# Warm-up matmuls on the tensor engine while the first rows load, fed from a pre-filled part of the operand ring

A Trainium2 kernel in raw Bass, reviewed for correctness before it was run.

## The reference

~~~python
import numpy as np
import jax
import jax.numpy as jnp
def _softmax(x, axis=-1):
    return jax.nn.softmax(x, axis=axis)
def _gelu(x):
    return jax.nn.gelu(x, approximate=True)
def _silu(x):
    return jax.nn.silu(x)
def _sigmoid(x):
    return jax.nn.sigmoid(x)
def _layernorm(x, axis=-1, eps=1e-05):
    m = jnp.mean(x, axis=axis, keepdims=True)
    v = jnp.var(x, axis=axis, keepdims=True)
    return (x - m) / jnp.sqrt(v + eps)
def _scatter_add(tgt, idx, src, axis=0):
    return tgt.at[idx].add(src)
def _segment_sum(src, seg, n):
    return jax.ops.segment_sum(src, seg, n)
kernel_name = 'mk_adj_preln_d1_adj_r2_f6f162'
def setup_inputs(seed: int=0):
    np.random.seed(seed)
    _w = jnp.asarray
    def _rec_inputs():
        import jax
        import jax.numpy as jnp
        _gk = jax.random.key(seed)
        x = 7.22e-05 + 1 * jax.random.normal(jax.random.fold_in(_gk, 1), (1354, 512), jnp.float32)
        _a = jax.random.bernoulli(jax.random.fold_in(_gk, 2), 0.00295421, (1354, 1354))
        _a = jnp.logical_or(_a, jnp.swapaxes(_a, -1, -2))
        _a = jnp.logical_or(_a, jnp.eye(1354, dtype=bool))
        _af = _a.astype(jnp.float32)
        _d = jnp.maximum(_af.sum(-1), 1.0) ** (-0.5)
        _af = _af * _d[..., :, None] * _d[..., None, :]
        adj = _af
        return (x, adj)
    x, adj = _rec_inputs()
    def _L0_gnn_setup():
        import jax, jax.numpy as jnp
        import numpy as np
        N = 4096
        D = 512
        def adjacent_mat(adj):
            adj = adj + jnp.eye(adj.shape[0], dtype=adj.dtype)
            deg = jnp.sum(adj, axis=1)
            dinv = jnp.where(deg > 0, deg ** (-0.5), 0.0).astype(adj.dtype)
            return dinv[:, None] * adj * dinv[None, :]
        key = jax.random.key(seed)
        k1, k2 = jax.random.split(key)
        x = jax.random.normal(k1, (N, D), dtype=jnp.float32)
        Coefficient2 = 1e-08 * jnp.ones((N, N), dtype=jnp.float32)
        A = jax.random.uniform(k2, (N, N), dtype=jnp.float32)
        return {'x': x, 'Coefficient2': Coefficient2, 'A': A}
    _L0_gnn_all = _L0_gnn_setup()
    _L0_gnn_in = {k: v for k, v in _L0_gnn_all.items() if k in ()}
    del _L0_gnn_all
    return {'x': x, 'adj': adj}
def reference(x, adj):
    import jax
    import jax.numpy as jnp
    def _L0_gnn_ref(x, Coefficient2, A):
        import jax, jax.numpy as jnp
        import numpy as np
        N = 4096
        D = 512
        def adjacent_mat(adj):
            adj = adj + jnp.eye(adj.shape[0], dtype=adj.dtype)
            deg = jnp.sum(adj, axis=1)
            dinv = jnp.where(deg > 0, deg ** (-0.5), 0.0).astype(adj.dtype)
            return dinv[:, None] * adj * dinv[None, :]
        A_c = jax.lax.stop_gradient(A)
        adj = adjacent_mat((A_c + A_c.T) * 0.5)
        y = Coefficient2 @ adj
        y = y @ x
        return y
    h = jnp.maximum(_layernorm(x, axis=-1), 0.0)
    x = x + _L0_gnn_ref(h, adj, adj)
    return x
_drawn_inputs = setup_inputs
def setup_inputs(seed=0):
    import zlib
    import numpy as np
    out = dict(_drawn_inputs(seed))
    spreads = {}
    factors = {}
    for name, (base, spread) in spreads.items():
        noise = np.random.default_rng([zlib.crc32(name.encode()), seed]).standard_normal(out[name].shape)
        drawn = base * np.exp(spread * noise) if base else spread * noise
        out[name] = jnp.asarray(drawn.astype(out[name].dtype))
    for name, factor in factors.items():
        out[name] = (out[name] * factor).astype(out[name].dtype)
    return out
~~~

## The kernel before

This version passed the check below.

~~~python
import concourse.bass as bass
from concourse import mybir
from contextlib import ExitStack
P = 128
def graph_layer(nc: bass.Bass, x: bass.AP, A: bass.AP, AT_in: bass.AP, out: bass.AP):
    f32 = mybir.dt.float32
    f32r = mybir.dt.float32r
    ALU = mybir.AluOpType
    ACT = mybir.ActivationFunctionType
    N, D = out.shape
    NB = -(-N // P)
    FULL = NB - 1
    TAIL = N - FULL * P
    DUP = P - TAIL
    MIX = 3 * TAIL - P
    YROWS = A.shape[0] - NB * P
    X, Y = FULL, NB
    T64 = 64
    LO = 8
    LOC = LO * P
    HIC = N - LOC
    SECOND = [*range(LO, NB - 2), NB - 1, NB - 2]
    AROWS = 6
    XBUFS = 3
    SLOTS = 3
    EPS = 1e-5
    TINY = 1.1754943508222875e-38
    FIRST_CUTS = ((0, 512), (512, LOC), (LOC, N))
    def rows_of(b):
        return YROWS if b == Y else P
    def cols_of(i):
        return TAIL if i == NB - 1 else P
    ctx = ExitStack()
    with ctx:
        def sb(name, shape, dt):
            return ctx.enter_context(nc.sbuf_tensor(name, shape, dt))
        def sem(name):
            return ctx.enter_context(nc.semaphore(name))
        def next_offset():
            return -(-nc.sbuf_base // 32) * 32
        def at(name, shape, dt, offset):
            return nc.alloc_sbuf_tensor_at(name, shape, dt, offset=offset)
        z_at = next_offset()
        sb("zone_z", [P, NB * 2 * D], f32)
        g_at = next_offset()
        sb("zone_g", [P, NB * 2 * D], f32)
        S = at("S", [P, AROWS, N], f32, z_at)
        x_at = z_at + -(-AROWS * N * 4 // 32) * 32
        x_in = at("x_in", [P, XBUFS, D], f32, x_at)
        xr = at("xr", [P, XBUFS, D], f32, x_at + XBUFS * D * 4)
        z = at("z", [P, NB, 2, D], f32r, z_at)
        g = at("g", [P, NB, 2, D], f32r, g_at)
        x_res = at("x_res", [P, NB, D], f32, g_at)
        y_out = at("y_out", [P, NB, D], f32, g_at + NB * D * 4)
        AT = sb("AT", [P, NB + 1, N], f32)
        S_hi = sb("S_hi", [P, NB + 1, HIC], f32)
        ring = sb("ring", [P, SLOTS, 2, NB * P], f32r)
        rest_tail = sb("rest_tail", [P, D], f32r)
        eye2 = sb("eye2", [P, P], f32)
        eye2_x = sb("eye2_x", [P, TAIL], f32)
        eye2_y = sb("eye2_y", [P, TAIL], f32)
        minus_rests = sb("minus_rests", [P, 1], f32)
        dup_rows = sb("dup_rows", [P, 1], f32)
        head_sign = sb("head_sign", [P, 1], f32)
        neg_half = sb("neg_half", [P, 2], f32)
        x_sum = sb("x_sum", [P, NB + 1], f32)
        minus_mean = sb("minus_mean", [P, NB + 1], f32)
        squares = sb("squares", [P, NB + 1], f32)
        part_sums = sb("part_sums", [P, 3], f32)
        row_sum = sb("row_sum", [P, NB + 1], f32)
        base = sb("base", [P, NB + 1, 2], f32)
        power = sb("power", [P, NB + 1, 2], f32)
        d_scale = sb("d_scale", [P, NB + 1], f32)
        g_scale = sb("g_scale", [P, NB + 1], f32)
        bank = [ctx.enter_context(nc.psum_tensor(f"bank{b}", [P, D], f32)) for b in range(8)]
        load_first = [sem(f"load_first{j}") for j in range(len(FIRST_CUTS))]
        load_row = [sem(f"load_row{b}") for b in range(1, NB + 1)]
        load_x = [sem(f"load_x{b}") for b in range(NB + 1)]
        res_done = sem("res_done")
        tail_z_done = sem("tail_z_done")
        out_done = sem("out_done")
        zeroed = sem("zeroed")
        eye_ready = sem("eye_ready")
        tail_eyes_ready = sem("tail_eyes_ready")
        masks_set = sem("masks_set")
        masks_ready = sem("masks_ready")
        diag_added = sem("diag_added")
        row_summed = sem("row_summed")
        row_total = sem("row_total")
        degree_ready = sem("degree_ready")
        x_summed = sem("x_summed")
        mean_ready = sem("mean_ready")
        squares_ready = sem("squares_ready")
        var_ready = sem("var_ready")
        power_ready = sem("power_ready")
        d_ready = sem("d_ready")
        scale_ready = sem("scale_ready")
        xr_ready = sem("xr_ready")
        g_head = sem("g_head")
        g_scaled = sem("g_scaled")
        g_ready = sem("g_ready")
        hi_copied = sem("hi_copied")
        heads = sem("heads")
        rests = sem("rests")
        chunk_used = sem("chunk_used")
        bank_done = sem("bank_done")
        z_head = sem("z_head")
        drained = sem("drained")
        C_SECOND = FULL + 1
        C_THIRD = C_SECOND + len(SECOND)
        NCHUNKS = C_THIRD + NB
        def wait_slot(engine, c):
            before = c - SLOTS
            if before == FULL:
                engine.wait_ge(bank_done, LO)
            elif before >= 0:
                engine.wait_ge(chunk_used, before + 1 if before < FULL else before)
        def column(c):
            if c < C_THIRD:
                i = SECOND[c - C_SECOND]
                return S_hi, (i - LO) * P, cols_of(i)
            return AT, (c - C_THIRD) * P, cols_of(c - C_THIRD)
        block = ctx.enter_context(nc.Block())
        @block.sync
        def _(sp):
            def fetch_x(b):
                r = rows_of(b)
                if b >= XBUFS:
                    sp.wait_ge(xr_ready, b - XBUFS + 1)
                sp.dma_start(x_in[0:r, b % XBUFS, :], x[b * P:b * P + r, :]).then_inc(load_x[b], 16)
            fetch_x(0)
            for j, (c0, c1) in enumerate(FIRST_CUTS):
                sp.dma_start(AT[:, 0, c0:c1], AT_in[0:P, c0:c1]).then_inc(load_first[j], 16)
                sp.dma_start(S[:, 0, c0:c1], A[0:P, c0:c1]).then_inc(load_first[j], 16)
            for b in range(1, NB + 1):
                r = rows_of(b)
                fetch_x(b)
                sp.dma_start(AT[0:r, b, :], AT_in[b * P:b * P + r, :]).then_inc(load_row[b - 1], 16)
                if b >= AROWS:
                    sp.wait_ge(rests, b - AROWS + 1)
                    sp.wait_ge(hi_copied, b - AROWS + 1)
                sp.dma_start(S[0:r, b % AROWS, :], A[b * P:b * P + r, :]).then_inc(load_row[b - 1], 16)
            sp.wait_ge(drained, LO + SECOND.index(NB - 1) + 1)
            sp.dma_start(z[TAIL:P, X, 0, :].bitcast(f32), rest_tail[0:DUP, :].bitcast(f32)).then_inc(tail_z_done, 16)
            sp.dma_start(z[TAIL:MIX, X, 1, :].bitcast(f32),
                         rest_tail[DUP:TAIL, :].bitcast(f32)).then_inc(tail_z_done, 16)
            sp.wait_ge(chunk_used, C_THIRD - 1)
            sp.dma_start(x_res[:, 0:FULL, :], x[0:FULL * P, :].rearrange("(k p) d -> p k d", p=P)
                         ).then_inc(res_done, 16)
            sp.dma_start(x_res[:, FULL, :], x[FULL * P:NB * P, :]).then_inc(res_done, 16)
            for m in range(FULL):
                sp.wait_ge(drained, NB + m + 1)
                sp.dma_start(out[m * P:(m + 1) * P, :], y_out[:, m, :]).then_inc(out_done, 16)
            sp.wait_ge(drained, 2 * NB)
            for p0, p1 in ((0, T64), (T64, TAIL)):
                sp.dma_start(out[FULL * P + p0:FULL * P + p1, :], y_out[p0:p1, FULL, :]).then_inc(out_done, 16)
            sp.wait_ge(out_done, (NB + 1) * 16)
        @block.gpsimd
        def _(pool):
            nc.gpsimd.memset(eye2[:], 0.0).then_inc(zeroed, 1)
            nc.gpsimd.memset(neg_half[:], -0.5)
            pool.wait_ge(zeroed, 1)
            nc.gpsimd.affine_select(out=eye2[:], in_=eye2[:], compare_op=ALU.not_equal, fill=2.0, base=0,
                                    pattern=[[-1, P]], channel_multiplier=1).then_inc(eye_ready, 1)
            def add_diagonal(b):
                r = rows_of(b)
                if b == 0:
                    pool.wait_ge(eye_ready, 1)
                    pool.wait_ge(load_first[0], 32)
                else:
                    pool.wait_ge(load_row[b - 1], 32)
                if b < FULL:
                    blocks, eye = S[:, b % AROWS, b * P:(b + 1) * P], eye2[:, :]
                else:
                    pool.wait_ge(tail_eyes_ready, 4)
                    blocks, eye = S[0:r, b % AROWS, FULL * P:N], (eye2_x if b == X else eye2_y)[0:r, :]
                nc.gpsimd.tensor_tensor(blocks, blocks, eye, ALU.add).then_inc(diag_added, 1)
            def powers(b):
                r = rows_of(b)
                pool.wait_ge(squares_ready, b + 1)
                nc.gpsimd.tensor_scalar(base[0:r, b, 0:1], squares[0:r, b:b + 1], 1.0 / D, EPS,
                                        ALU.mult, ALU.add).then_inc(var_ready, 1)
                pool.wait_ge(var_ready, b + 1)
                pool.wait_ge(degree_ready, b + 1)
                nc.gpsimd.tensor_tensor(power[0:r, b, :], base[0:r, b, :], neg_half[0:r, :],
                                        ALU.pow).then_inc(power_ready, 1)
            def tail_masks():
                nc.gpsimd.memset(eye2_x[:], 0.0).then_inc(masks_set, 1)
                nc.gpsimd.memset(eye2_y[:], 0.0).then_inc(masks_set, 1)
                nc.gpsimd.memset(minus_rests[:], -1.0).then_inc(masks_set, 1)
                nc.gpsimd.memset(dup_rows[:], 1.0).then_inc(masks_set, 1)
                nc.gpsimd.memset(head_sign[:], -1.0).then_inc(masks_set, 1)
                pool.wait_ge(masks_set, 5)
                nc.gpsimd.affine_select(out=eye2_x[:], in_=eye2_x[:], compare_op=ALU.not_equal, fill=2.0, base=0,
                                        pattern=[[-1, TAIL]], channel_multiplier=1).then_inc(tail_eyes_ready, 1)
                nc.gpsimd.affine_select(out=eye2_y[:], in_=eye2_y[:], compare_op=ALU.not_equal, fill=2.0, base=0,
                                        pattern=[[-1, TAIL]], channel_multiplier=1).then_inc(tail_eyes_ready, 1)
                nc.gpsimd.affine_select(out=minus_rests[:], in_=minus_rests[:], compare_op=ALU.is_gt, fill=0.0,
                                        base=TAIL, pattern=[[0, 1]], channel_multiplier=-1).then_inc(masks_ready, 1)
                nc.gpsimd.affine_select(out=dup_rows[:], in_=dup_rows[:], compare_op=ALU.is_ge, fill=0.0,
                                        base=-TAIL, pattern=[[0, 1]], channel_multiplier=1).then_inc(masks_ready, 1)
                nc.gpsimd.affine_select(out=head_sign[:], in_=head_sign[:], compare_op=ALU.is_ge, fill=1.0,
                                        base=-TAIL, pattern=[[0, 1]], channel_multiplier=1).then_inc(masks_ready, 1)
                pool.wait_ge(tail_eyes_ready, 2)
                nc.gpsimd.affine_select(out=eye2_x[:], in_=eye2_x[:], compare_op=ALU.not_equal, fill=2.0, base=-TAIL,
                                        pattern=[[-1, TAIL]], channel_multiplier=1).then_inc(tail_eyes_ready, 1)
                nc.gpsimd.affine_select(out=eye2_y[:, DUP:TAIL], in_=eye2_y[:, DUP:TAIL], compare_op=ALU.not_equal,
                                        fill=2.0, base=-TAIL, pattern=[[-1, TAIL - DUP]],
                                        channel_multiplier=1).then_inc(tail_eyes_ready, 1)
            add_diagonal(0)
            powers(0)
            add_diagonal(1)
            powers(1)
            add_diagonal(2)
            tail_masks()
            for b in range(2, NB + 1):
                if b + 1 <= NB:
                    add_diagonal(b + 1)
                powers(b)
        @block.scalar
        def _(act):
            def x_moments(b):
                r = rows_of(b)
                if b >= XBUFS:
                    act.wait_ge(g_ready, b - XBUFS + 1)
                act.wait_ge(load_x[b], 16)
                nc.scalar.activation(xr[0:r, b % XBUFS, :], x_in[0:r, b % XBUFS, :], ACT.Copy,
                                     accum_out=x_sum[0:r, b:b + 1]).then_inc(x_summed, 1)
                act.wait_ge(x_summed, b + 1)
                nc.scalar.mul(minus_mean[0:r, b:b + 1], x_sum[0:r, b:b + 1], -1.0 / D).then_inc(mean_ready, 1)
            def x_centre(b):
                r = rows_of(b)
                act.wait_ge(mean_ready, b + 1)
                nc.scalar.activation(xr[0:r, b % XBUFS, :], x_in[0:r, b % XBUFS, :], ACT.Square,
                                     bias=minus_mean[0:r, b:b + 1],
                                     accum_out=squares[0:r, b:b + 1]).then_inc(squares_ready, 1)
                act.wait_ge(squares_ready, b + 1)
                nc.scalar.activation(xr[0:r, b % XBUFS, :], x_in[0:r, b % XBUFS, :], ACT.Relu,
                                     bias=minus_mean[0:r, b:b + 1]).then_inc(xr_ready, 1)
            def head_row(k):
                wait_slot(act, k)
                act.wait_ge(row_summed, k + 3)
                nc.scalar.copy(ring[:, k % SLOTS, 0, 0:LOC], S[:, k % AROWS, 0:LOC]).then_inc(heads, 1)
            def copy_hi(b):
                r = rows_of(b)
                act.wait_ge(row_summed, b + 3)
                nc.scalar.copy(S_hi[0:r, b, :], S[0:r, b % AROWS, LOC:N]).then_inc(hi_copied, 1)
            def scale_g(b):
                r = rows_of(b)
                act.wait_ge(scale_ready, b + 1)
                act.wait_ge(xr_ready, b + 1)
                nc.scalar.activation(g[0:r, min(b, FULL), b - min(b, FULL), :], xr[0:r, b % XBUFS, :], ACT.Copy,
                                     scale=g_scale[0:r, b:b + 1]).then_inc(g_head, 1)
            def head_column(c):
                source, c0, cols = column(c)
                wait_slot(act, c)
                v = ring[:, c % SLOTS, 0, :].rearrange("p (k c) -> p k c", c=P)
                nc.scalar.copy(v[:, :, 0:cols], source[:, 0:NB, c0:c0 + cols]).then_inc(heads, 1)
            def z_evac(i, src):
                r = cols_of(i)
                for part in (0,) if i < FULL else (0, 1):
                    nc.scalar.activation(z[0:r, i, part, :], src[0:r, :], ACT.Copy,
                                         scale=d_scale[0:r, i:i + 1]).then_inc(z_head, 1)
            x_moments(0)
            x_centre(0)
            head_row(0)
            scale_g(0)
            copy_hi(0)
            x_moments(1)
            x_centre(1)
            for n in range(1, FULL):
                head_row(n)
                copy_hi(n)
                x_moments(n + 1)
                scale_g(n)
                x_centre(n + 1)
            head_row(X)
            copy_hi(X)
            x_moments(Y)
            x_centre(Y)
            scale_g(X)
            copy_hi(Y)
            scale_g(Y)
            act.wait_ge(hi_copied, NB + 1)
            head_column(C_SECOND)
            head_column(C_SECOND + 1)
            act.wait_ge(rests, FULL + 1)
            act.wait_ge(g_ready, NB + 1)
            for i in range(LO):
                act.wait_ge(bank_done, i + 1)
                z_evac(i, bank[i])
            head_column(C_SECOND + 2)
            for s, i in enumerate(SECOND):
                act.wait_ge(chunk_used, C_SECOND + s)
                z_evac(i, bank[s])
                head_column(C_THIRD + s)
            for m in range(len(SECOND), NB):
                head_column(C_THIRD + m)
        @block.vector
        def _(dve):
            def add_first_rows():
                for j, (c0, c1) in enumerate(FIRST_CUTS):
                    dve.wait_ge(load_first[j], 32)
                    if j == 0:
                        dve.wait_ge(diag_added, 1)
                    nc.vector.scalar_tensor_tensor(out=S[:, 0, c0:c1], in0=S[:, 0, c0:c1], scalar=1.0,
                                                   in1=AT[:, 0, c0:c1], op0=ALU.mult, op1=ALU.add,
                                                   accum_out=part_sums[:, j:j + 1]).then_inc(row_summed, 1)
                dve.wait_ge(row_summed, 3)
                nc.vector.reduce_sum(row_sum[:, 0:1], part_sums[:, :], mybir.AxisListType.X).then_inc(row_total, 1)
                dve.wait_ge(row_total, 1)
            def add_rows(b):
                r = rows_of(b)
                dve.wait_ge(load_row[b - 1], 32)
                dve.wait_ge(diag_added, b + 1)
                nc.vector.scalar_tensor_tensor(out=S[0:r, b % AROWS, :], in0=S[0:r, b % AROWS, :], scalar=1.0,
                                               in1=AT[0:r, b, :], op0=ALU.mult, op1=ALU.add,
                                               accum_out=row_sum[0:r, b:b + 1]).then_inc(row_summed, 1)
                dve.wait_ge(row_summed, b + 3)
            def degree(b):
                r = rows_of(b)
                nc.vector.tensor_scalar(base[0:r, b, 1:2], row_sum[0:r, b:b + 1], 0.5, TINY,
                                        ALU.mult, ALU.max).then_inc(degree_ready, 1)
            def scales(b):
                r = rows_of(b)
                dve.wait_ge(power_ready, b + 1)
                nc.vector.scalar_tensor_tensor(out=d_scale[0:r, b:b + 1], in0=row_sum[0:r, b:b + 1], scalar=0.0,
                                               in1=power[0:r, b, 1:2], op0=ALU.is_gt, op1=ALU.mult
                                               ).then_inc(d_ready, 1)
                dve.wait_ge(d_ready, b + 1)
                nc.vector.tensor_scalar(g_scale[0:r, b:b + 1], d_scale[0:r, b:b + 1], 0.5, power[0:r, b, 0:1],
                                        ALU.mult, ALU.mult).then_inc(scale_ready, 1)
            def rest_row(k):
                dve.wait_ge(heads, k + 1)
                nc.vector.tensor_tensor(ring[:, k % SLOTS, 1, 0:LOC], S[:, k % AROWS, 0:LOC],
                                        ring[:, k % SLOTS, 0, 0:LOC].bitcast(f32), ALU.subtract).then_inc(rests, 1)
            def mixed_tail(dst, head, source):
                return nc.vector.scalar_tensor_tensor(out=dst, in0=head, scalar=minus_rests[0:MIX, :], in1=source,
                                                      op0=ALU.mult, op1=ALU.add)
            def rest_tail_row():
                dve.wait_ge(heads, X + 1)
                dve.wait_ge(masks_ready, 3)
                mixed_tail(ring[0:MIX, X % SLOTS, 1, 0:LOC], ring[0:MIX, X % SLOTS, 0, 0:LOC].bitcast(f32),
                           S[0:MIX, Y % AROWS, 0:LOC]).then_inc(rests, 1)
            def rest_g(b):
                dve.wait_ge(g_head, b + 1)
                nc.vector.scalar_tensor_tensor(out=g[:, b, 1, :], in0=xr[:, b % XBUFS, :],
                                               scalar=g_scale[:, b:b + 1], in1=g[:, b, 0, :].bitcast(f32),
                                               op0=ALU.mult, op1=ALU.subtract).then_inc(g_ready, 1)
            def tail_g(b):
                r = rows_of(b)
                part = b - X
                dve.wait_ge(g_head, b + 1)
                dve.wait_ge(scale_ready, b + 1)
                nc.vector.tensor_scalar(xr[0:r, b % XBUFS, :], xr[0:r, b % XBUFS, :], g_scale[0:r, b:b + 1],
                                        dup_rows[0:r, :], ALU.mult, ALU.mult).then_inc(g_scaled, 1)
                dve.wait_ge(g_scaled, part + 1)
                nc.vector.scalar_tensor_tensor(out=g[0:r, FULL, part, :], in0=g[0:r, FULL, part, :].bitcast(f32),
                                               scalar=head_sign[0:r, :], in1=xr[0:r, b % XBUFS, :],
                                               op0=ALU.mult, op1=ALU.add).then_inc(g_ready, 1)
            def rest_column(c):
                source, c0, cols = column(c)
                dve.wait_ge(heads, c + 1)
                v = ring[:, c % SLOTS, :, :].rearrange("p t (k c) -> p t k c", c=P)
                nc.vector.tensor_tensor(v[:, 1, 0:FULL, 0:cols], source[:, 0:FULL, c0:c0 + cols],
                                        v[:, 0, 0:FULL, 0:cols].bitcast(f32), ALU.subtract)
                mixed_tail(v[0:MIX, 1, FULL, 0:cols], v[0:MIX, 0, FULL, 0:cols].bitcast(f32),
                           source[0:MIX, Y, c0:c0 + cols]).then_inc(rests, 1)
            def z_rest(i, src, so_far):
                r = cols_of(i)
                dst = z[0:r, i, 1, :] if i < FULL else rest_tail[0:r, :]
                dve.wait_ge(z_head, so_far)
                nc.vector.scalar_tensor_tensor(out=dst, in0=src[0:r, :], scalar=d_scale[0:r, i:i + 1],
                                               in1=z[0:r, i, 0, :].bitcast(f32), op0=ALU.mult,
                                               op1=ALU.subtract).then_inc(drained, 1)
            def result(m):
                r = cols_of(m)
                dve.wait_ge(chunk_used, C_THIRD + m)
                nc.vector.tensor_tensor(y_out[0:r, m, :], bank[(3 + m) % 8][0:r, :], x_res[0:r, m, :],
                                        ALU.add).then_inc(drained, 1)
            add_first_rows()
            degree(0)
            rest_row(0)
            scales(0)
            rest_g(0)
            for n in range(1, FULL):
                add_rows(n)
                degree(n)
                if n > 1:
                    rest_g(n - 1)
                rest_row(n)
                scales(n)
            add_rows(X)
            degree(X)
            rest_g(FULL - 1)
            add_rows(Y)
            degree(Y)
            rest_tail_row()
            scales(X)
            scales(Y)
            tail_g(X)
            tail_g(Y)
            dve.wait_ge(hi_copied, NB + 1)
            rest_column(C_SECOND)
            rest_column(C_SECOND + 1)
            for i in range(LO):
                z_rest(i, bank[i], i + 1)
            rest_column(C_SECOND + 2)
            so_far = LO
            for s, i in enumerate(SECOND):
                so_far += 1 if i < FULL else 2
                z_rest(i, bank[s], so_far)
                rest_column(C_THIRD + s)
            dve.wait_ge(res_done, 32)
            for m in range(NB):
                result(m)
                if m + len(SECOND) < NB:
                    rest_column(C_THIRD + m + len(SECOND))
        @block.tensor
        def _(pe):
            def product(dst, c, at_col, m, rhs, r, parts, first, final):
                stationary = ring[0:r, c % SLOTS, parts[0], at_col:at_col + m]
                return nc.tensor.matmul(dst, stationary, rhs[0:r, parts[1], :], start=first, stop=final)
            def step(k):
                pe.wait_ge(heads, k + 1)
                pe.wait_ge(g_head, k + 1)
                for parts in ((0, 0), (1, 0), (0, 1)):
                    if parts == (1, 0):
                        pe.wait_ge(rests, k + 1)
                    if parts == (0, 1):
                        pe.wait_ge(g_ready, k + 1)
                    for i in range(LO):
                        last = product(bank[i][:, :], k, i * P, P, g[:, k], P, parts, k == 0 and parts == (0, 0),
                                       False)
                last.then_inc(chunk_used, 1)
            def tail_step():
                pe.wait_ge(rests, X + 1)
                pe.wait_ge(g_ready, NB + 1)
                for i in range(LO):
                    product(bank[i][:, :], X, i * P, P, g[:, FULL], P, (0, 0), False, False)
                    product(bank[i][:, :], X, i * P, P, g[:, FULL], MIX, (1, 1), False, True).then_inc(bank_done, 1)
            def output(c, dst, m, operand, order):
                pe.wait_ge(rests, c + 1)
                for at_k, k in enumerate(order):
                    if c == C_THIRD and k == LO:
                        pe.wait_ge(drained, LO + 1)
                    if c == C_THIRD and k == FULL - 1:
                        pe.wait_ge(drained, NB)
                    if c == C_THIRD and k == FULL:
                        pe.wait_ge(tail_z_done, 32)
                    ways = ((0, 0), (0, 1), (1, 0)) if k < FULL else ((0, 0), (1, 1))
                    for parts in ways:
                        last = product(dst, c, k * P, m, operand[:, k], MIX if parts == (1, 1) else P, parts,
                                       at_k == 0 and parts == (0, 0), at_k == NB - 1 and parts == ways[-1])
                last.then_inc(chunk_used, 1)
            for k in range(FULL):
                step(k)
            tail_step()
            for s, i in enumerate(SECOND):
                pe.wait_ge(drained, s + 1)
                output(C_SECOND + s, bank[s][0:cols_of(i), :], cols_of(i), g, range(NB))
            pe.wait_ge(drained, LO)
            for m in range(NB):
                if m + 4 > LO:
                    pe.wait_ge(drained, m + 4)
                order = [*range(FULL - 1), FULL, FULL - 1] if m == 0 else range(NB)
                output(C_THIRD + m, bank[(3 + m) % 8][0:cols_of(m), :], cols_of(m), z, order)
def kernel(x, adj):
    import numpy as np
    import concourse.bacc as bacc
    from concourse.bass_utils import run_bass_kernel_spmd
    nc = bacc.Bacc("TRN2", target_bir_lowering=False, num_devices=1)
    x = np.ascontiguousarray(x)
    adj = np.ascontiguousarray(adj)
    n = x.shape[0]
    full = n // P * P
    tail = n - full
    order = np.concatenate([np.arange(n), full + np.arange(P - tail), full + np.arange(tail),
                            full + np.arange(P - tail, tail)])
    def blocks(a):
        return np.ascontiguousarray(np.pad(a[order], ((0, -len(order) % 32), (0, 0))))
    arrays, args = {}, []
    for name, a in (("x", blocks(x)), ("adj", blocks(adj)), ("adj_t", blocks(adj.T))):
        arrays[f"in_{name}_dram"] = a
        args.append(nc.dram_tensor(f"in_{name}_dram", a.shape, mybir.dt.from_np(a.dtype), kind="ExternalInput").ap())
    args.append(nc.dram_tensor("out_dram", x.shape, mybir.dt.float32, kind="ExternalOutput").ap())
    graph_layer(nc, *args)
    r = run_bass_kernel_spmd(nc, [arrays], core_ids=[0])
    return r.results[0]["out_dram"]
~~~

## The change

The tensor engine's clock starts at half rate and rises only after a few microseconds of sustained matmul work. While the first row blocks are still loading, this version has VectorE fill 640 columns of the last ring slot with ones. TensorE then runs 26 throwaway 128x128x512 float32r matmuls from that slot into the last of the eight accumulation banks. The real products should then start at the full clock, and `step(0)` restarts that bank with `start=True`, so the throwaway sums vanish.

~~~diff
--- before.py
+++ after.py
@@ -22,8 +22,9 @@
     SECOND = [*range(LO, NB - 2), NB - 1, NB - 2]
     AROWS = 6
     XBUFS = 3
     SLOTS = 3
+    WARM = 26
     EPS = 1e-5
     TINY = 1.1754943508222875e-38
     FIRST_CUTS = ((0, 512), (512, LOC), (LOC, N))
     def rows_of(b):
@@ -78,8 +79,9 @@
         load_x = [sem(f"load_x{b}") for b in range(NB + 1)]
         res_done = sem("res_done")
         tail_z_done = sem("tail_z_done")
         out_done = sem("out_done")
+        warm_ready = sem("warm_ready")
         zeroed = sem("zeroed")
         eye_ready = sem("eye_ready")
         tail_eyes_ready = sem("tail_eyes_ready")
         masks_set = sem("masks_set")
@@ -377,8 +379,9 @@
                 r = cols_of(m)
                 dve.wait_ge(chunk_used, C_THIRD + m)
                 nc.vector.tensor_tensor(y_out[0:r, m, :], bank[(3 + m) % 8][0:r, :], x_res[0:r, m, :],
                                         ALU.add).then_inc(drained, 1)
+            nc.vector.memset(ring[:, SLOTS - 1, 0, 0:P + D].bitcast(f32), 1.0).then_inc(warm_ready, 1)
             add_first_rows()
             degree(0)
             rest_row(0)
             scales(0)
@@ -452,8 +455,12 @@
                     for parts in ways:
                         last = product(dst, c, k * P, m, operand[:, k], MIX if parts == (1, 1) else P, parts,
                                        at_k == 0 and parts == (0, 0), at_k == NB - 1 and parts == ways[-1])
                 last.then_inc(chunk_used, 1)
+            pe.wait_ge(warm_ready, 1)
+            for _ in range(WARM):
+                nc.tensor.matmul(bank[LO - 1][:, :], ring[:, SLOTS - 1, 0, 0:P], ring[:, SLOTS - 1, 0, P:P + D],
+                                 start=True, stop=True)
             for k in range(FULL):
                 step(k)
             tail_step()
             for s, i in enumerate(SECOND):
~~~

## The check

The check is the build for the chip, then a run in the instruction-level simulator with its race detector on. The run must end, and the outputs must be finite and agree with the reference within bounds. The ways it can end:

A. it passes
B. a data race: two accesses to the same memory (SBUF, PSUM or DRAM) that nothing orders, a PSUM bank conflict among them
C. a semaphore race: a wait that different increments can meet, or an increment or clear that is not ordered with a wait and can change what the wait sees
D. deadlock or hang: instructions wait on each other for ever, whether the build finds the cycle, the simulator stops, or the run times out
E. NaN or inf turns up in an output or on the way
F. wrong values: finite, but they differ from the reference by more than the check allows
G. a read of memory that was never written or still holds another tile's data, or an access out of bounds
H. the build refuses the kernel: no space, an operand or instruction that the hardware rules do not allow, or a check of the builder such as low-precision accumulation
I. the chip stops the program with an error

## The review, before the run

With N = 1354, NB = 11, FULL = 10, TAIL = 74, LO = 8, LOC = 1024 and SLOTS = 3. The change touches ring slot 2 (part 0, columns 0:640), `bank[7]` and the semaphore `warm_ready`.

**Ring slot 2, memset before warm matmuls.** The memset is the first VectorE instruction and carries `.then_inc(warm_ready, 1)`. TensorE does `pe.wait_ge(warm_ready, 1)` before the loop. There is one increment and one wait. Columns 0:P and P:P+D are exactly the 640 filled, and a slot row has 1408. There is no uninitialised read.

**Ring slot 2, memset before its first real write.** `head_row(2)` on ScalarE writes `ring[:, 2, 0, 0:1024]` after `act.wait_ge(row_summed, k + 3)`, that is 5. VectorE's `add_rows(2)` gives the fifth increment, behind the memset in the same in-order queue. The passing version already relies on this kind of order: the first `tensor_tensor` of `rest_column` has no increment of its own. Safe.

**Ring slot 2, warm matmul reads before that write.** This is the doubtful place. ScalarE overwrites columns 0:640, which 26 TensorE instructions read, so it needs some order from TensorE to ScalarE.
- `head_row(2)` begins with `wait_slot(act, 2)`. There `before = 2 - 3 = -1`, so neither branch runs and nothing is waited for. The first `chunk_used` wait falls at k = 3.
- `row_summed >= 5` depends on VectorE. Up to `add_rows(2)` VectorE waits on `load_first`, `load_row`, `diag_added`, `row_summed`, `row_total`, `heads`, `power_ready`, `d_ready` and `g_head`. None is raised by TensorE.
- `diag_added` and `power_ready` come from GpSimd, which waits on loads, its own masks and `var_ready`, `squares_ready` and `degree_ready`. None leads back to TensorE.
- The loads for b = 1 and 2 have no recycling waits: `b >= XBUFS` and `b >= AROWS` are both false.
- Earlier ScalarE work waits on x loads, its own sums, `mean_ready` and `xr_ready`, and on `row_summed` and `scale_ready`. Its first `g_ready` wait is in `x_moments(3)`, after `head_row(2)`, and VectorE raises that anyway.
- The warm matmuls increment nothing. The first signal after them in TensorE order is `chunk_used` at the end of `step(0)`, first consumed by `head_row(3)`.

So no chain of semaphores runs from the warm reads to the ScalarE write. In time they probably stay apart. By the Trainium skill's "TensorE: Matmul & The Clock Gate" figures, 26 matmuls of N = 512 take about 7 to 11 µs if float32r streams a column per cycle. Row block 2 arrives only after several megabytes of loads. That is luck of timing, not order. A detector that follows semaphores should report a write-after-read conflict between ScalarE and TensorE. The old code needed no wait here because slots 0 to 2 had no earlier user; the warm-up gives slot 2 one.

**Bank 7.** Only TensorE touches it until `bank_done`. `step(0)` uses `start=True` for k == 0 and parts (0, 0), so the warm sums are overwritten in order. No other engine reads the bank before `act.wait_ge(bank_done, i + 1)`. Safe.

**Semaphore and deadlock.** VectorE's memset waits for nothing, so TensorE always proceeds. Other counts are unchanged.

**Build.** The operands are legal: 128 stationary columns, 512 moving columns, one bank. The memset goes through `.bitcast(f32)` into a float32r tensor. A rule that compute producers of float32r matmul operands must round could refuse it. The passing version already writes `z` through a float32 bitcast, though by DMA. 1.0 needs no rounding.

**Numerics.** Ones summed over 128 rows give 128, which is discarded.

Least trusted: `head_row(2)` writing slot 2 with no wait on TensorE. A semaphore on the last warm matmul, awaited by ScalarE before `head_row(2)`, or a private buffer, would close it.

Chances: A 11%, B 75%, C 1%, D 1%, E 1%, F 1%, G 1%, H 8%, I 1%.

Forecast: B.

## The result

The version failed with a data race.

~~~text
RaceCondition: Single-core race (core 0)
WRITE(ring) without proper synchronization with prior op READ(ring) which is PE instruction #26, but this WRITE is only synchronized with PE instructions through #0.
Prior Instruction I-806 :  PE Matmult out=[dt.float32@bank7_set:[[512, 128], [1, 512]]] in=[dt.float32r@ring_set+5760:[[8448, 128], [1, 512]], dt.float32r@ring_set+5632:[[8448, 128], [1, 128]]] start_tensor_calc=True stop_tensor_calc=True tile_size=(128, 128) tile_position=(0, 0) 
Current Instruction I-310 : ACT TensorCopy wait:S[row_summed]>=5 out=[dt.float32r@ring_set+5632:[[8448, 128], [1, 1024]]] in=[dt.float32@S_49_set+2708:[[8124, 128], [1, 1024]]]  update:S[heads]++1
~~~

## The repair

A later version passed the same check. Against the failing version:

~~~diff
--- before.py
+++ after.py
@@ -23,7 +23,7 @@
     AROWS = 6
     XBUFS = 3
     SLOTS = 3
-    WARM = 26
+    WARM = 32
     EPS = 1e-5
     TINY = 1.1754943508222875e-38
     FIRST_CUTS = ((0, 512), (512, LOC), (LOC, N))
@@ -380,7 +380,7 @@
                 dve.wait_ge(chunk_used, C_THIRD + m)
                 nc.vector.tensor_tensor(y_out[0:r, m, :], bank[(3 + m) % 8][0:r, :], x_res[0:r, m, :],
                                         ALU.add).then_inc(drained, 1)
-            nc.vector.memset(ring[:, SLOTS - 1, 0, 0:P + D].bitcast(f32), 1.0).then_inc(warm_ready, 1)
+            nc.vector.memset(g[:, FULL, 0, :].bitcast(f32), 1.0).then_inc(warm_ready, 1)
             add_first_rows()
             degree(0)
             rest_row(0)
@@ -458,8 +458,7 @@
                 last.then_inc(chunk_used, 1)
             pe.wait_ge(warm_ready, 1)
             for _ in range(WARM):
-                nc.tensor.matmul(bank[LO - 1][:, :], ring[:, SLOTS - 1, 0, 0:P], ring[:, SLOTS - 1, 0, P:P + D],
-                                 start=True, stop=True)
+                nc.tensor.matmul(bank[LO - 1][:, :], g[:, FULL, 0, 0:P], g[:, FULL, 0, :], start=True, stop=True)
             for k in range(FULL):
                 step(k)
             tail_step()
~~~

## Which parts matter

Each of these was run through the same check:

- only the part of the repair at lines 26 to 26 (from `WARM = 26`) of the failing version: failed with a data race, as before
- only the part of the repair at lines 383 to 383 (from `nc.vector.memset(ring[:, SLOTS - 1, 0, 0:P + D].bitcast(f32), 1.0).the`) of the failing version: read memory that it had not written, or went out of bounds ("RuntimeError: Attempt to read data for sbuf tensor ring (id: 17) accessed memory that's uninitialized")
- only the part of the repair at lines 461 to 462 (from `nc.tensor.matmul(bank[LO - 1][:, :], ring[:, SLOTS - 1, 0, 0:P], ring[`) of the failing version: read memory that it had not written, or went out of bounds ("RuntimeError: Attempt to read data for sbuf tensor g_53 (id: 12) accessed memory that's uninitialized")
- the repair without its part at lines 26 to 26 (from `WARM = 26`) of the failing version: passed the check
- the repair without its part at lines 383 to 383 (from `nc.vector.memset(ring[:, SLOTS - 1, 0, 0:P + D].bitcast(f32), 1.0).the`) of the failing version: read memory that it had not written, or went out of bounds ("RuntimeError: Attempt to read data for sbuf tensor g_53 (id: 12) accessed memory that's uninitialized")
- the repair without its part at lines 461 to 462 (from `nc.tensor.matmul(bank[LO - 1][:, :], ring[:, SLOTS - 1, 0, 0:P], ring[`) of the failing version: read memory that it had not written, or went out of bounds ("RuntimeError: Attempt to read data for sbuf tensor ring (id: 17) accessed memory that's uninitialized")

## Why

**The fault.** The warm-up borrows `ring[:, SLOTS - 1, 0, 0:P + D]`, part 0 of slot 2. TensorE reads it in all 26 throwaway matmuls. ScalarE later writes the same bytes in `head_row(2)`, and nothing makes ScalarE wait for TensorE first.

The message can be matched to the code. `ring` is `[P, SLOTS, 2, NB * P]` with NB * P = 1408, so a partition's row is 3 * 2 * 1408 = 8448 elements and slot 2, part 0 starts at 2 * 2 * 1408 = 5632. The prior instruction takes its stationary operand at 5632 and its moving operand at 5632 + 128 = 5760, and writes bank 7. Only the warm matmuls take both operands from `ring`.

The current instruction writes 1024 elements at 5632 and waits for `row_summed` to reach 5. `head_row(k)` waits for k + 3, so k = 2. Its source offset 2708 = 2 * 1354 is row slot 2 of `S`, which agrees.

**Why no order exists.** `head_row(2)` calls `wait_slot(act, 2)`, where `before = c - SLOTS` is -1, so neither branch waits. The waits that lead there on VectorE, GpSimd and the loads never depend on a TensorE increment. The warm matmuls carry no increment. TensorE's first signal is `last.then_inc(chunk_used, 1)` at the end of `step(0)`, and ScalarE first waits for it in `head_row(3)`, where `before` is 0. This fits "only synchronized with PE instructions through #0": ScalarE knows of no finished TensorE work. The passing version could skip these waits because slots 0 to 2 had no earlier user.

**The repair.** The memset and both matmul operands move to `g[:, FULL, 0, :]`. Its next writer is `scale_g(X)` on ScalarE. That call stands after the loop over n, hence after `head_row(3)` in ScalarE's queue, which waited for `chunk_used` to reach 1. The increment belongs to the last matmul of `step(0)`, behind every warm matmul in program order, so the chain covers the reads.

ScalarE also waits for `scale_ready` there, which VectorE raises after the memset. VectorE's own later write in `tail_g(X)` follows `g_head`. `y_out[:, 9, :]`, which aliases the same bytes of the zone, is written only after `chunk_used` reaches `C_THIRD + 9`. The repair therefore supplies a real order by choosing memory that is reused late; it does not merely silence the check.

**What the part runs decide.**
- The memset line and the matmul line must change together. With only one changed, one side still names `ring` and the other `g`, and the simulator reports an uninitialised read of whichever buffer was not filled.
- `WARM = 32` has nothing to do with the fault. Alone it fails with the same race, and the repair without it passes.

**Not settled.** Which of the 26 matmuls "#26" counts is not shown. Nor is whether, in time, the warm matmuls would still have been running when `head_row(2)` started. Raising a semaphore on the last warm matmul and waiting for it before `head_row(2)` should also work (not run).

## On a chip

Wrong results are unlikely even if the two overlap: the unordered side is a read whose product lands in `bank[7]`, and `step(0)` restarts that bank with `start=True` before anyone reads it, which per the Trainium skill's "PSUM — Partial Sum Buffer" page overwrites instead of adding. The ScalarE write itself does not depend on the warm matmuls. This rests on the code and that page; no chip run is shown.

## The review in hindsight

The forecast was right, and so was the place. The deciding step was to evaluate `wait_slot(act, 2)` with real numbers: "There `before = 2 - 3 = -1`, so neither branch runs". The review then followed every wait ahead of `head_row(2)` and found none that leads back to TensorE.

One remark is weaker than it sounds: "In time they probably stay apart." The review put 7 to 11 µs on the matmuls but no time on the loads. From the shapes, the three x blocks and six row blocks up to b = 2 are about 4.9 MB. At the DMA page's measured 425 GB/s that is roughly 12 µs, so against 11 µs the loads alone leave little margin; completion latency, the diagonal add and `add_rows(2)` come on top and were not estimated either. The timing remark did not carry the verdict, since the review argued from order.

It also noted that the warm sum "is discarded" without joining this to the race. Joined, the two say that the overlap should not spoil the output on a chip, which is a different question from whether the check objects.

## What to carry to other kernels

When a change borrows an existing buffer for scratch work, find that buffer's first regular write and ask whether it waits for the scratch readers. Ring code often skips the slot wait on the first round because the slots had no earlier user, and a scratch use breaks that premise. Look for memory whose next writer, under any tensor name that aliases those bytes, already stands behind a signal that the borrowing engine raises after its last scratch access, and move the fill and every read together: moving only one of them gave an uninitialised read here. A read whose result is thrown away still counts as an access for the race detector.
